# A change to a kernel

A Trainium2 kernel in raw Bass. Each change is traced through the code before it is run; then its result is given, and at the end why.

## The inputs

From the reference program:

~~~python
kernel_name = 'mk_decoder_preln_d2_seqx_r8_c05b1f'
~~~

The reference program's inputs, by name, type and shape:

~~~text
x: float32 [4, 256, 256]
ctx_512: float32 [4, 256, 64]
L0_attn_log_decay: float32 [16]
L0_attn_Wq: float32 [256, 256]
L0_attn_Wk: float32 [256, 256]
L0_attn_Wv: float32 [256, 256]
L0_attn_Wo: float32 [256, 256]
L0_attn_Wg1: float32 [256, 16]
L0_attn_Wg2: float32 [16, 256]
L0_attn_norm_w: float32 [256]
L0_xattn_W: float32 [1, 128]
L0_xattn_b: float32 [1]
L0_ffn_gate_w: float32 [16, 256]
L0_ffn_w1: float32 [16, 352, 256]
L0_ffn_w2: float32 [16, 256, 176]
L0_ffn_shared_w1: float32 [704, 256]
L0_ffn_shared_w2: float32 [256, 352]
L1_attn_wq: float32 [256, 256]
L1_attn_wk: float32 [256, 256]
L1_attn_wv: float32 [256, 256]
L1_attn_wo: float32 [256, 256]
L1_xattn_Wq: float32 [2048, 256]
L1_xattn_w_kc_q: float32 [16, 128, 192]
L1_xattn_w_kc_kv: float32 [16, 128, 64]
L1_xattn_W_qr: float32 [16, 192, 64]
L1_xattn_W_kr: float32 [16, 64, 64]
L1_xattn_Wo: float32 [256, 2048]
L1_ffn_gate_w: float32 [16, 256]
L1_ffn_w13: float32 [16, 352, 256]
L1_ffn_w2: float32 [16, 256, 176]
L1_ffn_sw13: float32 [704, 256]
L1_ffn_sw2: float32 [256, 352]
~~~

## The kernel

This version passes the check below. Parts that the changes do not touch are left out, as marked.

~~~python
from contextlib import ExitStack
import numpy as np
import concourse.bass as bass
from concourse import mybir
F32 = mybir.dt.float32
F32R = mybir.dt.float32r
BF16 = mybir.dt.bfloat16
ALU = mybir.AluOpType
ACT = mybir.ActivationFunctionType
AX = mybir.AxisListType.X
P = 128
D = 256
NB, SEQ = 4, 256
TILES = NB * SEQ // P
KD = D // P
HEADS, HD = 16, 16
EPS = 1e-5
NEG = -1e30
HALF = 512
# ... lines 20 to 23 left out
PACK = 4 * 128 + 256
RING = 5
LN_EXP = "natural_log_exp_and_others"
XH, XK, XQ, XR, XC = 16, 128, 192, 64, 64
# ... lines 28 to 30 left out
    at, n = {}, 0
    for name, width in (("wq", 4 * D), ("kcq", 4 * XQ), ("qrT", 2 * 4 * LO), ("krT", 4 * XC), ("kckv", 4 * XC), ("woT", 4 * D)):
        at[name] = (n, n + width)
# ... lines 34 to 37 left out
    at, n = {}, 0
    for name, width in (("cosq", 3 * 2 * SEQ), ("sinq", 3 * 2 * SEQ), ("coskv", SEQ), ("sinkv", SEQ)):
        at[name] = (n, n + width)
# ... lines 41 to 43 left out
def const_layout():
    at, n = {}, 0
    for name, width in (("ident", 128), ("dist", SEQ), ("causal", 128), ("even", 1), ("odd", 1), ("neg_qs", 128),
                        ("gmask", 6), ("even_s", 1), ("odd_s", 1), ("block_ones", 128),
                        ("cos", 2 * HD), ("sin", 2 * HD), ("expert_rows", 128)):
        at[name] = (n, n + width)
        n += width
# ... lines 51 to 56 stand in the diff
            return c.enter_context(nc.sbuf_tensor(name, shape, dt))
        def space(name, floats):
            sb(name, [P, floats], c=phase)
        def sem(name):
            return ctx.enter_context(nc.semaphore(name))
        ps = ctx.enter_context(nc.psum_tensor("ps", [P, 8, 512], F32))
        X = sb("X", [P, TILES, D])
        xn = sb("xn", [P, TILES, D])
# ... lines 65 to 71 left out
        identb = sb("identb", [P, 128], BF16)
        negqs = sb("negqs", [P, 128], BF16)
        def k(name):
            a, b = CONST[name]
            return cst[:, a:b]
        ident = k("ident")
        neg_qs = k("neg_qs")
# ... lines 79 to 90 left out
        phase = ExitStack()
        with phase:
# ... lines 93 to 95 left out
            P0 = sb("P0", [P, 2, HEADS, 256], c=phase)
            P1 = sb("P1", [P, 2, HEADS, 128], c=phase)
            sg = P0[:, 1, :, :].rearrange("p (n j a) q -> p n j (a q)", n=2, j=4)
            og = sb("og", [P, 2, 2, SEQ], c=phase)
            on = sb("on", [P, 2, SEQ], c=phase)
            with ExitStack() as layer0:
                xsig = sb("xsig", [P, TILES, SEQ], c=layer0)
                rrec = sb("rrec", [P, 2, SEQ], c=layer0)
                sq = sb("sq", [P, 512], c=layer0)
                rms = sb("rms", [P, 512], c=layer0)
                sgate = sb("sgate", [P, NB, 512], c=layer0)
# ... lines 107 to 117 left out
        phase = ExitStack()
        with phase:
            silu_g = sb("silu_g", [P, 2, HALF], c=phase)
            weighted_h = sb("weighted_h", [P, 2, HALF], c=phase)
            h_hi = sb("h_hi", [P, 2, HALF], F32R, c=phase)
            h_lo = sb("h_lo", [P, 2, HALF], F32R, c=phase)
# ... lines 124 to 126 left out
            wlo = sb("wlo", [P, RING, PACK], F32R, c=phase)
# ... lines 128 to 133 left out
            whi = sb("whi", [P, RING, PACK], F32R, c=phase)
            raw = sb("raw", [P, RING, PACK], c=phase)
# ... lines 136 to 138 left out
            nmx = sb("nmx", [P, TILES], c=phase)
            logits_s = sb("logits_s", [P, TILES, E], c=phase)
            exp_logits = sb("exp_logits", [P, TILES, E], c=phase)
            softmax_den = sb("softmax_den", [P, 2, TILES], c=phase)
            prob = sb("prob", [P, TILES, 18], c=phase)
# ... lines 144 to 149 stand in the diff
        with phase:
            merged_q = sb("merged_q", [P, GROUPS, KD, 2, 4 * LO], c=phase)
# ... lines 152 to 174 left out
        x_loaded = [sem(f"x_loaded{b}") for b in range(NB)]
        first_const, const_loaded = sem("first_const"), sem("const_loaded")
        wq_loaded, wkv_loaded, wg_loaded, wo_loaded, w1_loaded, xb_loaded, xb_b_loaded = map(
            sem, ("wq_loaded", "wkv_loaded", "wg_loaded", "wo_loaded", "w1_loaded", "xb_loaded", "xb_b_loaded"))
        x_done, x_part = sem("x_done"), sem("x_part")
        norm_stats, norm_var, norm_ln, norm_rstd, norm_done = map(sem, ("norm_stats", "norm_var", "norm_ln", "norm_rstd", "norm_done"))
        eps_ready = sem("eps_ready")
        setup_v = sem("setup_v")
# ... lines 183 to 189 stand in the diff
            sem, ("pe_s", "p_done", "max_done", "pe_ta", "ta_copied", "pe_tb", "tb_copied"))
        pe_o, og_ready, sq_ready, pe_ss, rms_ready, rec_ready, on_ready, pe_out = map(
            sem, ("pe_o", "og_ready", "sq_ready", "pe_ss", "rms_ready", "rec_ready", "on_ready", "pe_out"))
        pe_xb, pe_xa, xa_ready, xsig_ready, xsig_scaled, xb_part = map(sem, ("pe_xb", "pe_xa", "xa_ready", "xsig_ready", "xsig_scaled", "xb_part"))
        out_done = sem("out_done")
        wx_in = [sem(f"wx_in{u}") for u in range(2)]
        cx_in, kvc_in = sem("cx_in"), sem("kvc_in")
        (x_zeroed, kv_products, kv_rotated, pe_kv_tokens, kv_tokens_copied, pe_merged_q, merged_q_copied, pe_merged_s, merged_s_copied, pe_merged_o, merged_o_copied, pe_latent, rope_products, latent_rotated, pe_operand, operand_hi, pe_xscores, xmax_done,
         probs_scaled, pe_probs_t, probs_t_by_vector, probs_t_by_scalar, operand_lo, kv_hi, kv_lo, xprobs_done, pe_contexts, sums_inverted, contexts_copied, pe_xout) = map(sem, (
# ... lines 199 to 202 left out
        pe_ffn_xt, xt_hi, xt_lo, pe_logits, logits_copied, pe_logits_tok, logits_shifted, logits_exp, router_steps, pe_combine_t, combine_hi, combine_lo = map(
            sem, ("pe_ffn_xt", "xt_hi", "xt_lo", "pe_logits", "logits_copied", "pe_logits_tok", "logits_shifted", "logits_exp", "router_steps", "pe_combine_t", "combine_hi", "combine_lo"))
        router_w_in = sem("router_w_in")
        ffn_filled, expert_rows_ready, pe_row_shares, row_shares_copied = map(sem, ("ffn_filled", "expert_rows_ready", "pe_row_shares", "row_shares_copied"))
        raw_in = [[sem(f"raw_in{l}_{u}") for u in range(RING)] for l in range(2)]
        w_hi, w_lo = [[sem(f"{n}{l}") for l in range(2)] for n in ("w_hi", "w_lo")]
        pe_gate_part, pe_up_part, silu_done, gated, weighted, act_hi, act_lo, pe_down = [
            [sem(f"{n}{l}") for l in range(2)] for n in ("pe_gate_part", "pe_up_part", "silu_done", "gated", "weighted", "act_hi", "act_lo", "pe_down")]
        y_copied, pe_y_tokens = sem("y_copied"), sem("pe_y_tokens")
        block = ctx.enter_context(nc.Block())
        def router_base(l, hf):
            return 30 * l + (15 + 4 * l) * hf
# ... lines 215 to 221 stand in the diff
        def step_scores(n):
            return ps[:, 4 + 2 * (n % 2):6 + 2 * (n % 2), :]
# ... lines 224 to 230 stand in the diff
        PIECE_BANK = dict(x=2, q=0, k=2, v=0, g1=2, gate=0)
        XB_BANK = (1, 3)
# ... lines 233 to 259 left out
        def gate_bank(n):
            return 2 * (n - 1) if isinstance(n, int) and n in (1, 2) else 4
# ... lines 262 to 322 left out
        def _(v):
            def norm(n, b):
                norm_statistics(n, b)
                normalise(n, b)
            def norm_statistics(n, b):
# ... lines 328 to 340 left out
            def normalise(n, b):
                v.wait_ge(norm_rstd, norm_seq(n, b) + 1)
                for t in (2 * b, 2 * b + 1):
                    v.tensor_scalar(xn[:, t, :], X[:, t, :], mv[:, t, 0:1], rstd[:, t:t + 1],
                                    ALU.subtract, ALU.mult).then_inc(norm_done, 1)
            def flat(x):
                return x.rearrange("p m s -> p (m s)")
# ... lines 348 to 365 left out
            def scaled(l, b):
# ... lines 367 to 378 left out
            def add_out(l, b):
                v.wait_ge(pe_out, NB * l + b + 1)
                for t in range(2):
                    v.tensor_tensor(X[:, 2 * b + t, :], X[:, 2 * b + t, :], ps[:, out_bank(l, b), 256 * t:256 * t + 256], ALU.add).then_inc(
                        x_done if l else x_part, 1)
            def bilinear(b):
                for t in (2 * b, 2 * b + 1):
                    v.wait_ge(xb_part, t + 1)
                    v.wait_ge(norm_done, 2 * norm_seq(1, b) + t % 2 + 1)
                    v.scalar_tensor_tensor(X[:, t, :], xn[:, t, :], 1.0 - 0.6, xsig[:, t, :], ALU.mult, ALU.add).then_inc(x_done, 2)
            def decayed(n):
                v.wait_ge(pe_s, n + 1)
                b, half, k = n // 6, n // 3 % 2, n % 3
                if k == 0:
                    v.tensor_tensor(P1[:, b % 2, 8 * half:8 * half + 8, :], step_scores(n).rearrange("p i (h q) -> p (i h) q", h=4),
                                    DT[:, 8 * half:8 * half + 8, 0:128], ALU.mult).then_inc(p_done, 1)
                else:
                    v.tensor_tensor(by_group(P0, b, half, k - 1), step_scores(n).rearrange("p i (e q) -> p i e q", e=2),
                                    DT[:, 8 * half:8 * half + 8, :].rearrange("p (i m e) q -> p i m e q", i=2, m=2)[:, :, k - 1], ALU.mult).then_inc(p_done, 1)
            def row_max(n):
                v.wait_ge(pe_s, STEPS + n + 1)
# ... lines 400 to 402 left out
            def copy_transposed(n):
                v.wait_ge(pe_ta, n + 1)
                b, half, k = n // 6, n // 3 % 2, n % 3
                if k == 0:
                    v.tensor_copy(P0[:, b % 2, 8 * half:8 * half + 4, 0:128], ps[:, 2, :].rearrange("p (h q) -> p h q", h=4)).then_inc(ta_copied, 1)
# ... lines 408 to 460 stand in the diff
                        project1(b, j)
                for turn in range(HALVES + 4):
                    for k in range(3):
                        n = 3 * turn + k
                        if n < STEPS:
# ... lines 466 to 479 left out
                        if (turn, k) == (HALVES, 2):
                            normalise(4, 0)
                            normalise(4, 1)
                        if (turn, k) == (HALVES + 1, 1):
                            normalise(4, 2)
                normalise(4, NB - 1)
# ... lines 486 to 492 stand in the diff
            def weight_shared(l, n):
                v.wait_ge(silu_done[l], n + 1)
                weight(l, n, n, silu_g)
            def act_low(l, n, u):
                v.wait_ge(act_hi[l], n + 1)
                v.tensor_tensor(h_lo[:, u % 2, :], weighted_h[:, u % 2, :], h_hi[:, u % 2, :].bitcast(F32), ALU.subtract).then_inc(act_lo[l], 1)
            def combine_rest(l, hf):
                v.wait_ge(combine_hi, 2 * l + hf + 1)
# ... lines 501 to 509 stand in the diff
                for i, last in blocks(v):
                    for u in range(2 * RING):
                        n = i * (2 * RING) + u
                        if isinstance(n, int) and n < EARLY:
                            continue
                        slot, hf = half_chunk(i, last, u)
# ... lines 516 to 549 left out
            def router_maxima(l, hf):
                base = router_base(l, hf)
                half = slice(4 * hf, 4 * hf + 4)
                v.wait_ge(pe_logits_tok, 2 * l + hf + 1)
                lg = ps[:, router_bank(l, hf), 0:128].rearrange("p (t e) -> p t e", t=4)[:, :, 0:E]
                v.tensor_reduce(nmx[:, half], lg, AX, ALU.max, negate=True).then_inc(router_steps, 1)
                v.wait_ge(router_steps, base + 1)
                v.tensor_tensor(logits_s[:, half, :], lg, nmx[:, half].unsqueeze(2).to_broadcast([P, 4, E]), ALU.add).then_inc(logits_shifted, 1)
            def router_probabilities(l, hf):
# ... lines 559 to 567 left out
            def router_choice(l, hf):
# ... lines 569 to 579 left out
                v.tensor_tensor(comb[:, half, 0:E], prob[:, half, 0:E], left[:, half, 0:E], ALU.subtract).then_inc(router_steps, 1)
                v.wait_ge(router_steps, base + 15)
                if l == 1:
                    v.tensor_reduce(softmax_den[:, 0, half], comb[:, half, 0:E], AX, ALU.add).then_inc(router_steps, 1)
                    v.wait_ge(router_steps, base + 16)
                    v.tensor_scalar(softmax_den[:, 0, half], softmax_den[:, 0, half], 1e-20, None, ALU.add).then_inc(router_steps, 1)
                    v.wait_ge(router_steps, base + 17)
                    v.reciprocal(softmax_den[:, 1, half], softmax_den[:, 0, half]).then_inc(router_steps, 1)
                    v.wait_ge(router_steps, base + 18)
# ... lines 589 to 595 stand in the diff
                    n = 3 * w + j
                    v.wait_ge(pe_latent, n + 1)
                    if w >= 1:
                        v.wait_ge(latent_rotated, 2 * (n - 3) + 2)
                    v.tensor_tensor(r1[:, j, :], ps[:, n % 2, :], kx("cosq")[:, 512 * TILE_ORDER[j]:512 * TILE_ORDER[j] + 512], ALU.mult).then_inc(rope_products, 1)
                    v.tensor_tensor(r2[:, j, :], ps[:, n % 2, :], kx("sinq")[:, 512 * TILE_ORDER[j]:512 * TILE_ORDER[j] + 512], ALU.mult).then_inc(rope_products, 1)
                gm = k("gmask").rearrange("p (j e) -> p j e", j=3)
                for hg in range(GROUPS):
# ... lines 604 to 608 left out
                    for part in range(2):
                        v.wait_ge(pe_merged_s, 2 * hg + part + 1)
                        for piece, j, e in ((0, 0, 0), (0, 0, 1), (1, 1, 0), (2, 1, 1), (3, 2, 0), (3, 2, 1)):
                            col = XC * ((j + e) % 2)
# ... lines 613 to 701 left out
        def _(a):
            def norm(n, b):
                if n == 0 and b == 0:
                    a.wait_ge(eps_ready, 2)
                a.wait_ge(norm_var, 2 * norm_seq(n, b) + 2)
                a.activation(lnvar[:, 2 * b:2 * b + 2], mv[:, 2 * b:2 * b + 2, 1], ACT.Ln, bias=epsc[:, 0:1]).then_inc(norm_ln, 1)
                a.wait_ge(norm_ln, norm_seq(n, b) + 1)
                a.activation(rstd[:, 2 * b:2 * b + 2], lnvar[:, 2 * b:2 * b + 2], ACT.Exp, scale=-0.5).then_inc(norm_rstd, 1)
# ... lines 710 to 712 left out
            def transposed_tokens(i, b):
                a.wait_ge(pe_xt, i + 1)
                a.activation(xT4[:, :, b, :], ps[:, 7 if i >= NB else PIECE_BANK["x"], :].rearrange("p (k s) -> p k s", k=KD), ACT.Copy).then_inc(xt_ready, 1)
            def attention0():
# ... lines 717 to 726 left out
                values(0)
                gate_inner(0)
                transposed_tokens(1, 1)
                gate(0)
                a.preload_act_table_set(LN_EXP)
                norm(0, 2)
# ... lines 733 to 784 stand in the diff
                a.wait_ge(rms_ready, b + 1)
                a.activation(rrec[:, :, :].rearrange("p m s -> p (m s)"), rms[:, :], ACT.Exp, scale=-0.5).then_inc(rec_ready, 1)
            def queries(b):
                a.wait_ge(pe_q, b + 1)
                a.activation(qT[:, b].rearrange("p m s -> p (m s)"), ps[:, PIECE_BANK["q"], :], ACT.Silu).then_inc(q_ready, 1)
            def keys(b):
                a.wait_ge(pe_k, b + 1)
                a.activation(kE[:, b].rearrange("p m s -> p (m s)"), ps[:, PIECE_BANK["k"], :], ACT.Silu, scale=k("even")).then_inc(k_ready, 1)
                a.activation(kO[:, b].rearrange("p m s -> p (m s)"), ps[:, PIECE_BANK["k"], :], ACT.Silu, scale=k("odd")).then_inc(k_ready, 1)
            def values(b):
                a.wait_ge(pe_v, b + 1)
                if b == 0:
                    a.wait_ge(pad_ready, 1)
                for st in range(2):
                    a.activation(value_columns(2 * b + st), ps[:, PIECE_BANK["v"], 256 * st:256 * st + 256].rearrange("p (h e) -> p h e", h=HEADS), ACT.Silu).then_inc(v_ready, 1)
            def gate_inner(b):
                a.wait_ge(pe_g1, b + 1)
                a.activation(g1S[:, b, :], ps[0:HD, PIECE_BANK["g1"], 0:SEQ], ACT.Copy).then_inc(g1_ready, 1)
            def gate(b):
                a.wait_ge(pe_gate, b + 1)
                a.activation(sgate[:, b, :], ps[:, PIECE_BANK["gate"], :], ACT.Tanh, scale=0.5).then_inc(gate_ready, 1)
# ... lines 806 to 851 left out
            def probabilities(n):
# ... lines 853 to 863 left out
                last.then_inc(p_done, 1)
            def copy_transposed(n):
                a.wait_ge(pe_tb, n + 1)
                b, half, k = n // 6, n // 3 % 2, n % 3
                if k == 0:
                    a.activation(P0[:, b % 2, 8 * half + 4:8 * half + 8, 0:128], ps[:, 3, :].rearrange("p (h q) -> p h q", h=4), ACT.Copy).then_inc(tb_copied, 1)
                else:
# ... lines 871 to 881 stand in the diff
            def logit_exponentials(l, hf):
                a.wait_ge(logits_shifted, 2 * l + hf + 1)
                a.activation(exp_logits[:, 4 * hf:4 * hf + 4, :], logits_s[:, 4 * hf:4 * hf + 4, :], ACT.Exp).then_inc(logits_exp, 1)
            def spread_rows(l):
                a.activation(expert_rows[:, :], k("expert_rows")[0:64, :], ACT.Copy).then_inc(expert_rows_ready, 1)
            def silu(l, n, u):
                a.wait_ge(pe_gate_part[l], n + 1)
                a.activation(silu_g[:, u % 2, :], ps[:, gate_bank(n), :], ACT.Silu).then_inc(silu_done[l], 1)
            def act_high(l, n, u):
# ... lines 891 to 900 stand in the diff
                    for u in range(2 * RING):
                        n = i * (2 * RING) + u
                        if isinstance(n, int) and n < EARLY:
                            continue
                        silu(l, n, u)
                        act_high(l, n, u)
                        if isinstance(n, int) and n in (4, 6):
# ... lines 908 to 910 left out
                            a.activation(shares[0:E, hf, :], ps[0:E, 7, :], ACT.Copy).then_inc(combine_hi, 1)
# ... lines 912 to 1028 left out
        def _(pe):
            def mm(o, l, r, start, stop):
                return pe.matmul(o, l, r, start=start, stop=stop, skip_group_check=True)
            def transposed_tokens(l, b):
# ... lines 1033 to 1036 left out
                bank = 7 if l else PIECE_BANK["x"]
# ... lines 1038 to 1053 left out
            def gate(b):
                pe.wait_ge(g1_ready, b + 1)
                pe.wait_ge(v_ready, 2 * b + 2)
                for m in range(2):
                    last = mm(ps[:, PIECE_BANK["gate"], 256 * m:256 * m + 256], wg2[:, m, :], g1S[:, b, :], True, True)
                last.then_inc(pe_gate, 1)
            def gate_inner(b):
                pe.wait_ge(k_ready, 2 * b + 2)
                for kk in range(KD):
                    last = mm(ps[0:HD, PIECE_BANK["g1"], 0:SEQ], wg1[:, kk, :], xT4[:, kk, b, :], kk == 0, kk == KD - 1)
                last.then_inc(pe_g1, 1)
            def queries(b):
                pe.wait_ge(xt_ready, b + 1)
                if b >= 1:
                    pe.wait_ge(gate_ready, b)
                features(0, PIECE_BANK["q"], 0, b).then_inc(pe_q, 1)
            def keys(b):
                features(0, PIECE_BANK["k"], 1, b).then_inc(pe_k, 1)
            def values(b):
                pe.wait_ge(q_ready, b + 1)
                tokens(0, PIECE_BANK["v"], 2, b).then_inc(pe_v, 1)
            def links():
                for pair in range(2):
                    mm(ps[:, XB_BANK[pair], :], xb_w[:, 0:128], xb_c[:, 2 * pair:2 * pair + 2, :].rearrange("p b s -> p (b s)"), True, True).then_inc(pe_xb, 1)
            def link_rows():
                for t in range(TILES):
                    last = mm(ps[:, XA_BANK, t:t + 1], xb_c[:, t // 2, 128 * (t % 2):128 * (t % 2) + 128], xb_w[:, 128:129], True, True)
# ... lines 1081 to 1098 stand in the diff
                    pe.wait_ge(on_ready, 2 * (NB * l + b) + m + 1)
                    for t in range(2):
                        last = mm(ps[:, out_bank(l, b), 256 * t:256 * t + 256], on[:, m, 128 * t:128 * t + 128], wo[:, l, m, :], m + t == 0, m == 1)
                last.then_inc(pe_out, 1)
            def scores_by_key(n):
                b, half, k = n // 6, n // 3 % 2, n % 3
                if n >= 2:
                    pe.wait_ge(p_done, n - 1)
                heads = 4 if k == 0 else 2
                by_head = step_scores(n).rearrange("p i (h q) -> p i h q", h=heads)
                for h in range(heads):
                    m, e = divmod(h, 2) if k == 0 else (k - 1, h)
                    kk = (kE, kO)[e]
# ... lines 1112 to 1129 left out
            def scores_by_query(n):
# ... lines 1131 to 1137 left out
                for h in range(heads):
                    m, e = divmod(h, 2) if k == 0 else (k - 1, h)
                    kk = (kE, kO)[e]
# ... lines 1141 to 1160 left out
            def mixed_probabilities(b, quarter):
                st, m = divmod(quarter, 2)
# ... lines 1163 to 1183 left out
            def attention0():
# ... lines 1185 to 1190 left out
                queries(0)
                pe.wait_ge(wkv_loaded, 16)
                keys(0)
                values(0)
                pe.wait_ge(wg_loaded, 16 * 2)
                gate_inner(0)
# ... lines 1197 to 1258 stand in the diff
                y_tokens(0, 1)
                def query_or_key(b, j):
# ... lines 1261 to 1263 left out
                for b in range(NB):
# ... lines 1265 to 1267 left out
                    if b >= 1:
                        pe.wait_ge(v_ready, 2 * (NB + b))
# ... lines 1270 to 1311 left out
            def tokens_turned(l, hf):
                if (l, hf) == (0, 0):
                    pe.wait_ge(gate_ready, NB)
                if (l, hf) == (1, 0):
                    pe.wait_ge(rope_products, 6 * UNITS)
                if (l, hf) == (1, 1):
                    pe.wait_ge(logits_shifted, 2 * l + 1)
# ... lines 1319 to 1325 stand in the diff
                if hf:
                    pe.wait_ge(logits_shifted, 2 * l + 1)
                else:
                    pe.wait_ge(router_w_in, 16 * (l + 1))
                for kk in range(KD):
                    for part in range(2):
# ... lines 1332 to 1335 left out
            def logits_by_token(l, hf):
                pe.wait_ge(logits_copied, 2 * l + hf + 1)
                pe.transpose(ps[:, router_bank(l, hf), 0:128], logits_t[:, 128 * hf:128 * hf + 128], ident).then_inc(pe_logits_tok, 1)
            def combine_transposed(l, hf):
# ... lines 1340 to 1344 left out
                for t in range(4):
                    last = pe.transpose(ps[0:E, 7, 128 * t:128 * t + 128], comb[:, 4 * hf + t, :], ident)
                last.then_inc(pe_combine_t, 1)
            def shares_by_row(l, hf):
# ... lines 1349 to 1357 stand in the diff
                return last
            def gate_half(l, n, i, last, u):
                slot, hf = half_chunk(i, last, u)
# ... lines 1361 to 1387 stand in the diff
                        if isinstance(n, int) and n < EARLY - 1:
                            continue
                        if u < 2 * RING - 1:
                            gate_half(l, n + 1, i, last, u + 1)
                            if isinstance(n, int) and n == EARLY - 1:
# ... lines 1393 to 1414 left out
            def cross():
# ... lines 1416 to 1427 left out
                for hg in range(GROUPS):
                    slot = hg % 2
# ... lines 1430 to 1527 left out
                def output(w):
# ... lines 1529 to 1659 left out
def lay_out(i):
# ... lines 1661 to 1663 left out
    turn = np.arange(XC) ^ (XC // 2)
# ... lines 1665 to 1701 left out
~~~

## The check

Each version is built for the chip and then run in the instruction-level simulator with its race detector on. The run must end, and the outputs must be finite and agree with the reference within bounds. A version can fail by a data race, a semaphore race, a deadlock, NaN or inf, wrong values, a read of memory that it has not written, or a refusal by the build. The simulator fills memory that was never written with NaN and refuses most reads of bytes that still belong to an earlier tile. The race detector takes semaphore waits and drains, with what follows from them, as order. Queue order serves between TensorE's matmuls and transposes, except in the row-tile case below; on another engine it does not order a compute instruction's write after an earlier compute instruction's read, whatever the distance. It also counts as data races, when nothing orders them, two engines on one PSUM bank and 32-partition quadrant, reads included; two matmuls from different row tiles of one tiling mode into one bank and quadrant; and two Pool instructions in which different Q7 cores both read or both write the same 16 partitions, the cores being counted from each operand's start partition. A wait on an engine's compute instruction covers its earlier compute instructions. Most reads of SBUF or PSUM bytes last written under another tensor's name are refused, padding included.

## Change 1, to the kernel above

~~~diff
--- before.py
+++ after.py
@@ -51,6 +51,7 @@
     return at, n
 CONST, CONST_W = const_layout()
 CONST_FIRST = CONST["odd"][1]
+EARLY = 3
 def build(nc, d, out):
     with ExitStack() as ctx:
         def sb(name, shape, dt=F32, c=ctx):
@@ -144,6 +145,9 @@
             v8 = sb("v8", [P, TILES, 8], c=phase)
             left = sb("left", [P, TILES, 18], c=phase)
             comb = sb("comb", [P, TILES, E], c=phase)
+            whi_first = sb("whi_first", [P, EARLY, PACK], F32R, c=phase)
+        def high_weights(l, i, slot):
+            return whi_first if l == 0 and isinstance(i, int) and i == 0 and slot < EARLY else whi
         def token_half(part, kk, hf):
             return (xT_first, xT_second)[hf][:, part, kk, :]
         phase = ExitStack()
@@ -183,7 +187,7 @@
         dt_exp = sem("dt_exp")
         dt_ready = sem("dt_ready")
         pe_xt, xt_ready, pe_q, pe_k, pe_v, pe_g1, pe_gate, pe_f = map(sem, ("pe_xt", "xt_ready", "pe_q", "pe_k", "pe_v", "pe_g1", "pe_gate", "pe_f"))
-        g1_ready, gate_ready, q_ready, k_ready, v_ready = map(sem, ("g1_ready", "gate_ready", "q_ready", "k_ready", "v_ready"))
+        g1_ready, gate_ready, q_ready, k_ready, v_ready, pe_last_p0 = map(sem, ("g1_ready", "gate_ready", "q_ready", "k_ready", "v_ready", "pe_last_p0"))
         spread_ready = sem("spread_ready")
         rope_done, q_sum, k_sum, pe_turn = map(sem, ("rope_done", "q_sum", "k_sum", "pe_turn"))
         pe_s, p_done, max_done, pe_ta, ta_copied, pe_tb, tb_copied = map(
@@ -215,7 +219,6 @@
         def router_bank(l, hf):
             return 1 if l == 1 and hf == 0 else 7
         FIRST_ORDER = ((0, 0), (1, 0), (2, 0), (0, 1), (1, 1), (2, 1), (3, 0), (4, 0), (3, 1), (4, 1))
-        EARLY = 3
         SHARED_N = 2 * SHARED_CHUNKS
         HALVES = 2 * NB
         STEPS = 3 * HALVES
@@ -224,7 +227,9 @@
         def by_group(tile, b, half, m):
             return tile[:, b % 2, 8 * half:8 * half + 8, :].rearrange("p (i m e) q -> p i m e q", i=2, m=2)[:, :, m]
         def value_bank(l, b):
-            return 0 if l else 1
+            return 0 if l or b == NB - 1 else 1
+        def token_bank(l, hf, kk):
+            return 1 if (l, hf, kk) == (0, 0, 0) else 2 * kk + hf
         RECIPROCAL_BANK = 1
         def rope_bank(b, j):
             return 4 * ((b + 1) % 2) + j
@@ -408,53 +413,67 @@
                 else:
                     v.tensor_copy(by_group(P0, b, half, k - 1)[:, :, :, 128:256], ps[:, 2, :].rearrange("p (i e q) -> p i e q", i=2, e=2)).then_inc(ta_copied, 1)
             def attention0():
-                for turn in range(HALVES + 4):
-                    b = turn // 2 - 1
-                    if turn < 2:
+                for n in range(STEPS):
+                    turn, k = divmod(n, 3)
+                    b, at = turn // 2 - 1, (turn % 2, k)
+                    if n in (0, 3):
                         v.wait_ge(dt_ready, turn + 1)
-                    for k in range(3):
-                        n = 3 * turn + k
-                        if n < STEPS:
-                            decayed(n)
-                        if n == 1:
-                            normalise(0, 2)
-                            normalise(0, 3)
-                        if n == 3:
-                            v.wait_ge(const_loaded, 16)
-                            v.tensor_copy(identb[:, :], ident).then_inc(setup_v, 1)
-                            v.tensor_copy(negqs[:, :], neg_qs).then_inc(setup_v, 1)
-                        at = (turn % 2, k)
-                        if at == (0, 1) and 2 <= b <= NB + 1:
-                            normalise(2, b - 2)
-                        if at == (0, 1) and 1 <= b <= NB:
-                            scaled(0, b - 1)
-                        if at == (0, 1) and b == NB - 1:
-                            for c in range(EARLY):
-                                split_lo(0, c, c)
-                        if at == (0, 1) and b == NB:
-                            weight_shared(0, 0)
-                            router_probabilities(0, 0)
-                            act_low(0, 0, 0)
-                        if at == (1, 0) and 1 <= b <= NB:
-                            add_out(0, b - 1)
-                            norm_statistics(1, b - 1)
-                        if at == (1, 0) and b == NB:
-                            weight_shared(0, 1)
-                        if at == (1, 1) and 0 <= b < NB:
-                            v.wait_ge(pe_o, b + 1)
-                            v.wait_ge(gate_ready, b + 1)
-                            v.scalar_tensor_tensor(flat(og[:, b % 2]), sgate[:, b, :], 1.0, ps[:, value_bank(0, b), :], ALU.add, ALU.mult).then_inc(og_ready, 1)
-                        if at == (1, 1) and b == NB - 1:
-                            tokens_low(0, 0)
-                        if at == (1, 2) and 1 <= b <= NB:
-                            normalise(1, b - 1)
-                            bilinear(b - 1)
-                            norm_statistics(2, b - 1)
-                        if at == (1, 2) and b == NB - 1:
-                            router_maxima(0, 0)
-                        if at == (1, 2) and b == NB:
-                            act_low(0, 1, 1)
+                    decayed(n)
+                    if n == 1:
+                        normalise(0, 2)
+                        normalise(0, 3)
+                    if n == 3:
+                        v.wait_ge(const_loaded, 16)
+                        v.tensor_copy(identb[:, :], ident).then_inc(setup_v, 1)
+                        v.tensor_copy(negqs[:, :], neg_qs).then_inc(setup_v, 1)
+                    if at == (0, 1) and b >= 2:
+                        normalise(2, b - 2)
+                    if at == (0, 1) and b >= 1:
+                        scaled(0, b - 1)
+                    if at == (0, 2) and b == NB - 2:
+                        v.wait_ge(pe_last_p0, 1)
+                        split_lo(0, 0, 0)
+                        split_lo(0, 1, 1)
+                    if at == (1, 0) and b == NB - 2:
+                        gated_values(b)
+                    if at == (1, 0) and b >= 1:
+                        add_out(0, b - 1)
+                        norm_statistics(1, b - 1)
+                    if at == (1, 1) and 0 <= b < NB - 2:
+                        gated_values(b)
+                    if at == (1, 2) and 1 <= b < NB - 2:
+                        blocks_output(b - 1)
+                scaled(0, NB - 2)
+                blocks_output(NB - 3)
+                gated_values(NB - 1)
+                normalise(2, NB - 3)
+                add_out(0, NB - 2)
+                norm_statistics(1, NB - 2)
+                split_lo(0, 2, 2)
+                tokens_low(0, 0)
+                scaled(0, NB - 1)
+                blocks_output(NB - 2)
+                router_maxima(0, 0)
+                normalise(2, NB - 2)
+                add_out(0, NB - 1)
+                norm_statistics(1, NB - 1)
+                blocks_output(NB - 1)
                 normalise(2, NB - 1)
+                weight_shared(0, 0)
+                tokens_low(0, 1)
+                weight_shared(0, 1)
+                router_probabilities(0, 0)
+                act_low(0, 0, 0)
+                router_choice(0, 0)
+                act_low(0, 1, 1)
+            def gated_values(b):
+                v.wait_ge(pe_o, b + 1)
+                v.wait_ge(gate_ready, b + 1)
+                v.scalar_tensor_tensor(flat(og[:, b % 2]), sgate[:, b, :], 1.0, ps[:, value_bank(0, b), :], ALU.add, ALU.mult).then_inc(og_ready, 1)
+            def blocks_output(b):
+                normalise(1, b)
+                bilinear(b)
+                norm_statistics(2, b)
             def attention1():
                 for b in range(NB - 1):
                     for j in range(2):
@@ -486,7 +505,7 @@
             def tokens_low(l, hf):
                 for kk in range(KD):
                     v.wait_ge(xt_hi, 4 * l + 2 * hf + kk + 1)
-                    v.tensor_tensor(token_half(1, kk, hf), ps[:, 2 * kk + hf, :], token_half(0, kk, hf).bitcast(F32), ALU.subtract).then_inc(xt_lo, 1)
+                    v.tensor_tensor(token_half(1, kk, hf), ps[:, token_bank(l, hf, kk), :], token_half(0, kk, hf).bitcast(F32), ALU.subtract).then_inc(xt_lo, 1)
             def weight(l, n, u, gate):
                 v.wait_ge(pe_up_part[l], n + 1)
                 v.tensor_tensor(weighted_h[:, u % 2, :], ps[:, 5 + u % 2, :], gate[:, u % 2, :], ALU.mult).then_inc(weighted[l], 1)
@@ -501,9 +520,6 @@
                 v.tensor_tensor(shares[32:32 + E, hf, :], ps[0:E, 7, :], shares[0:E, hf, :].bitcast(F32), ALU.subtract).then_inc(combine_lo, 1)
             def experts(l):
                 weight_shared(l, 2)
-                if l == 0:
-                    tokens_low(0, 1)
-                    router_choice(0, 0)
                 act_low(l, 2, 2)
                 split_lo(l, 3, 3)
                 router_maxima(l, 1)
@@ -589,7 +605,7 @@
                     v.tensor_tensor(comb[:, half, 0:E], comb[:, half, 0:E], softmax_den[:, 1, half].unsqueeze(2).to_broadcast([P, 4, E]), ALU.mult).then_inc(router_steps, 1)
             def split_lo(l, c, slot):
                 v.wait_ge(w_hi[l], c + 1)
-                v.tensor_tensor(wlo[:, slot, :], raw[:, slot, :], whi[:, slot, :].bitcast(F32), ALU.subtract).then_inc(w_lo[l], 1)
+                v.tensor_tensor(wlo[:, slot, :], raw[:, slot, :], high_weights(l, c // RING if isinstance(c, int) else c, slot)[:, slot, :].bitcast(F32), ALU.subtract).then_inc(w_lo[l], 1)
             def cross():
                 v.wait_ge(x_done, 8 * 4)
                 def rope(w, j):
@@ -733,52 +749,57 @@
                 norm(0, 3)
                 decay(range(4, 8))
                 decay(range(12, 16))
-                for period in range(NB + 3):
+                for period in range(NB):
                     b, c = period - 1, period + 1
-                    if 1 <= b <= NB:
-                        if c <= NB:
-                            a.preload_act_table_set(LN_EXP)
+                    if b >= 1:
+                        a.preload_act_table_set(LN_EXP)
                         root(b - 1)
                     if b >= 2:
                         norm(2, b - 2)
-                    if b == NB - 1:
-                        a.wait_ge(p_done, STEPS)
+                    if c == NB:
                         for c_ in range(EARLY):
                             split_hi(0, c_, c_, 0)
-                        spread_rows(0)
-                        tokens_high(0, 0)
-                    if b == NB:
-                        logit_exponentials(0, 0)
-                        silu(0, 0, 0)
-                        silu(0, 1, 1)
-                        act_high(0, 0, 0)
-                        silu(0, 2, 2)
-                        a.preload_act_table_set(LN_EXP)
-                    if c < NB:
+                        squares(b)
+                        norm(1, b - 1)
+                    else:
                         queries(c)
                         keys(c)
                         if period == 0:
                             links(0)
                         gate_inner(c)
-                    if 1 <= b <= NB:
-                        if c < NB:
+                        if b >= 1:
                             a.preload_act_table_set(LN_EXP)
-                        norm(1, b - 1)
-                    if b == NB:
-                        act_high(0, 1, 1)
-                    if c < NB:
+                            norm(1, b - 1)
                         values(c)
-                    if 0 <= b < NB:
-                        a.wait_ge(og_ready, b + 1)
-                        a.activation(sq[:, :], og[:, b % 2].rearrange("p m s -> p (m s)"), ACT.Square).then_inc(sq_ready, 1)
-                    if b == NB - 1:
-                        copy_logits(0, 0)
-                    if c < NB:
+                        if b >= 0:
+                            squares(b)
                         if c + 1 < NB:
                             transposed_tokens(c + 1, c + 1)
                         gate(c)
                         if period == 0:
                             links(1)
+                root(NB - 2)
+                spread_rows(0)
+                norm(2, NB - 3)
+                squares(NB - 1)
+                tokens_high(0, 0)
+                norm(1, NB - 2)
+                root(NB - 1)
+                copy_logits(0, 0)
+                norm(2, NB - 2)
+                logit_exponentials(0, 0)
+                norm(1, NB - 1)
+                norm(2, NB - 1)
+                silu(0, 0, 0)
+                tokens_high(0, 1)
+                silu(0, 1, 1)
+                act_high(0, 0, 0)
+                silu(0, 2, 2)
+                copy_logits(0, 1)
+                act_high(0, 1, 1)
+            def squares(b):
+                a.wait_ge(og_ready, b + 1)
+                a.activation(sq[:, :], og[:, b % 2].rearrange("p m s -> p (m s)"), ACT.Square).then_inc(sq_ready, 1)
             def root(b):
                 a.wait_ge(pe_ss, b + 1)
                 a.activation(rms[:, :], ps[:, value_bank(0, b), :], ACT.Ln, bias=eps4[:, 0:1], scale=1.0 / HD).then_inc(rms_ready, 1)
@@ -871,11 +892,11 @@
                     a.activation(by_group(P1, b, half, k - 1), ps[:, 3, :].rearrange("p (i e q) -> p i e q", i=2, e=2), ACT.Copy).then_inc(tb_copied, 1)
             def split_hi(l, c, slot, turn):
                 a.wait_ge(raw_in[l][slot], 16 * (turn + 1))
-                a.activation(whi[:, slot, :], raw[:, slot, :], ACT.Copy).then_inc(w_hi[l], 1)
+                a.activation(high_weights(l, c // RING if isinstance(c, int) else c, slot)[:, slot, :], raw[:, slot, :], ACT.Copy).then_inc(w_hi[l], 1)
             def tokens_high(l, hf):
                 for kk in range(KD):
                     a.wait_ge(pe_ffn_xt, 4 * l + 2 * hf + kk + 1)
-                    a.activation(token_half(0, kk, hf), ps[:, 2 * kk + hf, :], ACT.Copy).then_inc(xt_hi, 1)
+                    a.activation(token_half(0, kk, hf), ps[:, token_bank(l, hf, kk), :], ACT.Copy).then_inc(xt_hi, 1)
             def copy_logits(l, hf):
                 a.wait_ge(pe_logits, 2 * l + hf + 1)
                 a.activation(logits_t[:, 128 * hf:128 * hf + 128], ps[:, router_bank(l, hf), 256:384], ACT.Copy).then_inc(logits_copied, 1)
@@ -891,10 +912,8 @@
                 a.wait_ge(weighted[l], n + 1)
                 a.activation(h_hi[:, u % 2, :], weighted_h[:, u % 2, :], ACT.Copy).then_inc(act_hi[l], 1)
             def experts(l):
+                a.wait_ge(pe_down[l], 1)
                 act_high(l, 2, 2)
-                if l == 0:
-                    tokens_high(0, 1)
-                    copy_logits(0, 1)
                 split_hi(l, 3, 3, 0)
                 logit_exponentials(l, 1)
                 for i, last in blocks(a):
@@ -1081,18 +1100,26 @@
                 last.then_inc(pe_xa, 1)
             def mixed_values(b, quarter):
                 st, m = divmod(quarter, 2)
-                if quarter == 0:
-                    pe.wait_ge(p_done, 6 * b + 6)
+                order = (2, 3, 0, 1) if b == NB - 1 else (0, 1, 2, 3)
+                if quarter == order[0]:
                     pe.wait_ge(v_ready, 2 * b + 2)
                     if b == 0:
                         pe.wait_ge(xsig_ready, TILES // 2)
+                    elif b == NB - 1:
+                        pe.wait_ge(gate_ready, NB)
                     else:
                         pe.wait_ge(rms_ready, b)
+                if b == NB - 1:
+                    pe.wait_ge(p_done, 6 * b + (5, 6, 4, 4)[quarter])
+                elif quarter == 0:
+                    pe.wait_ge(p_done, 6 * b + 6)
                 for e in range(2):
                     for g in range(4):
                         last = mm(ps[32 * g:32 * g + 32, value_bank(0, b), 256 * m + 128 * st:256 * m + 256], value_weights(2 * b + st, m, g, e),
-                                  (P0 if st == 0 else P1)[:, b % 2, 4 * g + 2 * m + e, :], st + m + e == 0, st + e == 2)
-                if quarter == 3:
+                                  (P0 if st == 0 else P1)[:, b % 2, 4 * g + 2 * m + e, :], quarter == order[0] and e == 0, quarter in order[2:] and e == 1)
+                if (b, quarter) == (NB - 2, 1):
+                    last.then_inc(pe_last_p0, 1)
+                if quarter == order[3]:
                     last.then_inc(pe_o, 1)
             def output(l, b):
                 for m in range(2):
@@ -1197,62 +1224,67 @@
                 pe.wait_ge(g1_ready, 1)
                 transposed_tokens(0, 1)
                 gate(0)
-                for turn in range(HALVES + 4):
-                    b, c = turn // 2 - 1, turn // 2 + 1
-                    for k_ in range(3):
-                        n, at = 3 * turn + k_, (turn % 2, k_)
-                        if n < STEPS:
-                            if n % 6 == 0:
-                                pe.wait_ge(q_ready, turn // 2 + 1)
-                                pe.wait_ge(k_ready, 2 * (turn // 2) + 2)
-                            if n == 1:
-                                pe.wait_ge(xa_ready, 1)
-                            scores_by_key(n)
-                        if c < NB and at == (0, 0):
-                            queries(c)
-                        if c < NB and at == (0, 1):
-                            keys(c)
-                        if 0 <= b < NB and at in ((0, 1), (0, 2)):
-                            mixed_values(b, k_ - 1)
-                        if 1 <= b <= NB and at == (0, 2):
-                            if b == 1:
-                                pe.wait_ge(wo_loaded, 16 * 2)
-                                pe.wait_ge(xsig_ready, TILES)
-                            else:
-                                pe.wait_ge(x_part, 2 * (b - 1))
-                            output(0, b - 1)
-                        if b == NB - 1 and at == (0, 2):
-                            tokens_turned(0, 0)
-                        if b == NB and at == (0, 2):
-                            up_half(0, 1, 0, False, 1)
-                            down_half(0, 0, 0, False, 0)
-                            up_half(0, 2, 0, False, 2)
-                            down_half(0, 1, 0, False, 1)
-                        if 0 <= b < NB and at == (1, 0):
-                            mixed_values(b, 2)
-                            mixed_values(b, 3)
-                        if b == NB - 1 and at == (1, 0):
-                            router_logits(0, 0)
-                            gate_half(0, 0, 0, False, 0)
-                        if c < NB and at == (1, 0):
-                            gate_inner(c)
-                        if c < NB and at == (1, 1):
-                            values(c)
-                        if c + 1 < NB and at == (1, 2):
-                            pe.wait_ge(g1_ready, c + 1)
-                            transposed_tokens(0, c + 1)
-                        if 0 <= b < NB and at == (1, 2):
-                            if b == 0:
-                                pe.wait_ge(const_loaded, 16)
-                            pe.wait_ge(sq_ready, b + 1)
-                            mm(ps[:, value_bank(0, b), :], k("block_ones"), sq[:, :], True, True).then_inc(pe_ss, 1)
-                        if b == NB - 1 and at == (1, 2):
-                            logits_by_token(0, 0)
-                            up_half(0, 0, 0, False, 0)
-                            gate_half(0, 1, 0, False, 1)
-                            gate_half(0, 2, 0, False, 2)
-                        if c < NB and at == (1, 2):
-                            gate(c)
+                for n in range(STEPS):
+                    turn, k_ = divmod(n, 3)
+                    b, c, at = turn // 2 - 1, turn // 2 + 1, (turn % 2, k_)
+                    if n % 6 == 0:
+                        pe.wait_ge(q_ready, turn // 2 + 1)
+                        pe.wait_ge(k_ready, 2 * (turn // 2) + 2)
+                    if n == 1:
+                        pe.wait_ge(xa_ready, 1)
+                    scores_by_key(n)
+                    if c < NB and at == (0, 0):
+                        queries(c)
+                    if c < NB and at == (0, 1):
+                        keys(c)
+                    if b >= 0 and at in ((0, 1), (0, 2)):
+                        mixed_values(b, k_ - 1)
+                    if b >= 1 and at == (0, 2):
+                        output0(b - 1)
+                    if b >= 0 and at == (1, 0):
+                        mixed_values(b, 2)
+                        mixed_values(b, 3)
+                    if c < NB and at == (1, 0):
+                        gate_inner(c)
+                    if c < NB and at == (1, 1):
+                        values(c)
+                    if c + 1 < NB and at == (1, 2):
+                        pe.wait_ge(g1_ready, c + 1)
+                        transposed_tokens(0, c + 1)
+                    if b >= 0 and at == (1, 2):
+                        sums_of_squares(b)
+                    if c < NB and at == (1, 2):
+                        gate(c)
+                for quarter in (2, 3, 0, 1):
+                    mixed_values(NB - 1, quarter)
+                output0(NB - 2)
+                tokens_turned(0, 0)
+                sums_of_squares(NB - 1)
+                gate_half(0, 0, 0, False, 0)
+                router_logits(0, 0)
+                output0(NB - 1)
+                logits_by_token(0, 0)
+                up_half(0, 0, 0, False, 0)
+                gate_half(0, 1, 0, False, 1)
+                gate_half(0, 2, 0, False, 2)
+                tokens_turned(0, 1)
+                up_half(0, 1, 0, False, 1)
+                up_half(0, 2, 0, False, 2)
+                router_logits(0, 1)
+                down_half(0, 0, 0, False, 0)
+                down_half(0, 1, 0, False, 1)
+            def output0(b):
+                if b == 0:
+                    pe.wait_ge(wo_loaded, 16 * 2)
+                    pe.wait_ge(xsig_ready, TILES)
+                else:
+                    pe.wait_ge(x_part, 2 * b)
+                output(0, b)
+            def sums_of_squares(b):
+                if b == 0:
+                    pe.wait_ge(const_loaded, 16)
+                pe.wait_ge(sq_ready, b + 1)
+                mm(ps[:, value_bank(0, b), :], k("block_ones"), sq[:, :], True, True).then_inc(pe_ss, 1)
             def attention1():
                 pe.wait_ge(w1_loaded, 16)
                 transposed_tokens(1, 0)
@@ -1319,7 +1351,7 @@
                 for kk in range(KD):
                     for t in range(4):
                         pe.wait_ge(norm_done, 2 * norm_seq(2 + 3 * l, 2 * hf + t // 2) + t % 2 + 1)
-                        last = pe.transpose(ps[:, 2 * kk + hf, 128 * t:128 * t + 128], xn[:, 4 * hf + t, 128 * kk:128 * kk + 128], ident)
+                        last = pe.transpose(ps[:, token_bank(l, hf, kk), 128 * t:128 * t + 128], xn[:, 4 * hf + t, 128 * kk:128 * kk + 128], ident)
                     last.then_inc(pe_ffn_xt, 1)
             def router_logits(l, hf):
                 pe.wait_ge(xt_lo, 4 * l + 2 * hf + 2)
@@ -1349,9 +1381,11 @@
                 pe.wait_ge(combine_lo, 2 * l + hf + 1)
                 pe.wait_ge(expert_rows_ready, l + 1)
                 mm(ps[:, 7, :], expert_rows[:, :], shares[:, hf, :], True, True).then_inc(pe_row_shares, 1)
-            def three(bank, slot, col, hf):
+            def three(bank, high, slot, col, hf, low_tokens=0):
                 first = True
-                for w, part in ((whi, 0), (wlo, 0), (whi, 1)):
+                for w, part in ((high, 0), (wlo, 0), (high, 1)):
+                    if part and low_tokens:
+                        pe.wait_ge(xt_lo, low_tokens)
                     for kk in range(KD):
                         last = mm(ps[:, bank, :], w[:, slot, col + 128 * kk:col + 128 * kk + 128], token_half(part, kk, hf), first, False)
                         first = False
@@ -1361,27 +1395,27 @@
                 pe.wait_ge(w_lo[l], i * RING + slot + 1)
                 if not isinstance(n, int) or n >= EARLY:
                     pe.wait_ge(silu_done[l], n)
-                three(gate_bank(n), slot, 0, hf).then_inc(pe_gate_part[l], 1)
+                if l == 0 and isinstance(n, int) and n == 0:
+                    pe.wait_ge(xt_hi, 2)
+                three(gate_bank(n), high_weights(l, i, slot), slot, 0, hf, 2 if l == 0 and isinstance(n, int) and n == 0 else 0).then_inc(pe_gate_part[l], 1)
             def up_half(l, n, i, last, u):
                 slot, hf = half_chunk(i, last, u)
                 if not isinstance(n, int) or n > 1:
                     pe.wait_ge(weighted[l], n - 1)
-                three(5 + u % 2, slot, 256, hf).then_inc(pe_up_part[l], 1)
+                three(5 + u % 2, high_weights(l, i, slot), slot, 256, hf).then_inc(pe_up_part[l], 1)
             def down_half(l, n, i, last, u):
                 slot, hf = half_chunk(i, last, u)
                 if isinstance(n, int) and n == 0:
                     pe.wait_ge(silu_done[l], EARLY)
                 pe.wait_ge(act_lo[l], n + 1)
+                high = high_weights(l, i, slot)
                 for mt in range(2):
                     first = isinstance(n, int) and n in (0, EARLY)
-                    for w, x in ((whi, h_hi), (wlo, h_hi), (whi, h_lo)):
+                    for w, x in ((high, h_hi), (wlo, h_hi), (high, h_lo)):
                         done = mm(ps[:, 2 * mt + hf, :], w[:, slot, 512 + 128 * mt:640 + 128 * mt], x[:, u % 2, :], first, False)
                         first = False
                 done.then_inc(pe_down[l], 1)
             def experts(l):
-                if l == 0:
-                    tokens_turned(0, 1)
-                    router_logits(0, 1)
                 for i, last in blocks(pe):
                     for u in range(2 * RING):
                         n = i * (2 * RING) + u
~~~

### Trace

1. Hunks, in order.
- `EARLY = 3` moves to module level.
- `whi_first` [P, 3, PACK] F32R is added (3*768*4 = 9216 bytes per partition), with a selector `high_weights`.
- Semaphore `pe_last_p0` is added.
- `value_bank(0, 3)` becomes 0, and `token_bank(0,0,0)` becomes bank 1.
- Vector `attention0` becomes a loop over 24 steps with a straight tail. `tokens_low(0,1)` and `router_choice(0,0)` leave `experts`.
- `split_lo` and `split_hi` select the weight tensor.
- Scalar `attention0` gets four periods and a tail, and loses `a.wait_ge(p_done, STEPS)`. `experts` gains `a.wait_ge(pe_down[l], 1)`.
- PE `mixed_values` gets a new quarter order for b=3. `attention0` gets a tail, `three` takes `high`, and up 2 now comes before down 0.

2. Norm order. `norm_seq` is unprinted and unchanged, so do the three engines keep the old sequence?
- The old vector order was (1,0),(2,0),(1,1),(2,1),(1,2),(2,2),(1,3),(2,3).
- In the new loop, turn 5 k=2 gives `blocks_output(0)`, and turn 6 k=1 gives `normalise(2,0)`. The tail gives (1,1),(2,1),(1,2),(2,2),(1,3),(2,3).
- Statistics run (1,0),(2,0),(1,1),(2,1),(1,2),(2,2),(1,3),(2,3).
- Scalar: period 2 does norm(1,0), period 3 does norm(2,0) and norm(1,1), and the tail does (2,1),(1,2),(2,2),(1,3),(2,3).
All three agree with the old order.

3. `mixed_values(3)`, order 2,3,0,1. `P1` is written at n=18 and n=21, so p_done 22 suffices, and quarters 2 and 3 wait for 18+4. Quarter 0 needs n=22 and waits for 23. Quarter 1 needs n=23 and waits for 24.
Accumulation: quarter 2 starts on columns 128:256. The Trainium skill's PSUM page says the first matmul clears the written-bits of the whole bank on its quadrants. Quarter 3 therefore overwrites 384:512. Quarter 0 overwrites 0:128 and adds on 128:256, and quarter 1 does likewise in its half. The sums are right.

4. Bank 0 for b=3. Its earlier user is gate(3), read by the scalar `gate`; `pe.wait_ge(gate_ready, NB)` closes that. `sums_of_squares(3)` writes bank 0 after the `gated_values(3)` read, through sq_ready 4. `root(3)` reads bank 0, and `gate_half(0,1)` overwrites it with gate_bank(1)=0. Between them `output0(3)` waits on on_ready, which comes from `scaled(0,3)` after rec_ready 4, which is after the Ln. Ordered.

5. Bank 1. `tokens_turned(0,0)` writes it, and `root(2)` reads it. PE `output0(2)` comes first and waits for `scaled(0,2)`, which needs rec_ready 3. `tokens_turned(0,1)` writes bank 1 again. `router_logits(0,0)` earlier waited for xt_lo 2, which follows both copies. Bank 3 is written by kk=1 after norm_done of (2,3), itself after `add_out(0,3)`. Bank 2 (token kk=1, then gate 2) is closed by the same xt_lo 2.
Banks 4 to 7 pass from scores to gate, up and router. `mixed_values(3,1)` waited for p_done 24, so every decayed read is over.

6. Could the loop's end deadlock? Vector n=20 waits `pe_last_p0`, signalled by PE after scores(20) and mixed(2,1), which need p_done 19 and 18. It then waits w_hi 1 and 2. Scalar period 3 runs `root(1)`, norm(2,0) and three `split_hi` before `squares(2)`, so w_hi does not depend on the waiter. `raw_in` is fed from DMA code left out; whether that waits on a late signal cannot be read.
n=21: `gated_values(2)` needs pe_o 3, whose PE work needs `output0(1)`. That uses on_ready from `scaled(0,1)` at n=19 and x_part 2. Then `add_out(0,1)` gets pe_out 2. The loop clears.

7. The tail.
- Vector `scaled(0,2)` waits for scalar `root(2)`, which waits for pe_ss 3, issued at n=23 after sq_ready 3.
- `gated_values(3)` gets pe_o 4. `normalise(2,1)` is served by scalar norm(2,1). `add_out(0,2)` is served by `output0(2)` with x_part 4.
- `tokens_low(0,0)` needs scalar `squares(3)`, then `tokens_high(0,0)`.
- Scalar norm(1,2) needs stats(1,2), which precede it on vector. `root(3)` needs PE sums(3). Then come `scaled(0,3)`, `output0(3)` with x_part 6, and logits copied, transposed and `router_maxima(0,0)`.
- logit_exponentials, norm(1,3) and norm(2,3) follow. `weight_shared(0,0)` takes silu 1 and up 1. `tokens_turned(0,1)` feeds `tokens_high(0,1)` and then `tokens_low(0,1)`.
- up 2 needs weighted 1. `router_logits(0,1)` needs xt_lo 4 and logits_shifted 1. down 0 needs silu_done 3 and act_lo 1; down 1 needs act_lo 2.
- Scalar `copy_logits(0,1)` precedes `act_high(0,1,1)` and needs only pe_logits 2, issued before down 0. No cycle.

8. Single buffers. `rrec` and `rms` rewritten by `root(3)`: pe_ss 4 follows PE's wait on on_ready of `scaled(0,2)`. `sq` rewritten by `squares(3)`: og_ready 4 follows pe_o 4, which follows sums(2). `on` rewritten by `scaled(0,3)`: `add_out(0,2)` waited for pe_out 3. `og[:, 1]` rewritten at b=3: pe_o 4 follows `output0(1)`.

9. up 2 now precedes down 0, so pe_up_part 3 no longer covers act_lo 1. Does `weight_shared(0,2)` overwrite `weighted_h[:, 0]` while `act_low(0,0,0)` still reads it? The queue alone does not order a vector write after an earlier vector read. `router_choice(0,0)` stands between them and ends with `v.wait_ge(router_steps, base + 15)`, a wait on a later vector instruction, which covers the read.
`h_hi[:, 0]`: scalar `act_high(0,2,2)` follows `a.wait_ge(pe_down[l], 1)`. `h_lo[:, 0]`: `act_low(0,2,2)` waits act_hi 3, hence that same wait. `silu_g[:, 0]`: `silu(0,2,2)` follows `act_high(0,0,0)`, which waited for weighted 1. `weighted_h[:, 1]` is next written after down 1 in PE order, and down 1 waited for act_lo 2.
For l=1, pe_down[1] comes from down 0, whose needs do not include `act_high(1,2,2)`; its place is in lines left out.

10. Weight selection. FIRST_ORDER gives slots 0..2 with half 0 for n=0..2, and the same slots with half 1 for n=3..5, all with i=0, so readers take `whi_first`. `split_hi` and `split_lo` use c // RING = 0 for c=0..2. Later blocks, symbolic i and layer 1 fall to `whi`. Writer and reader names agree. `gate_half(0,0)` waits xt_hi 2 and w_lo 1, then xt_lo 2 before the low tokens.

11. Early writes over the attention phase. `wlo` slots 0 and 1 are written after `pe_last_p0`, raised on the last read of `P0[:, 0]` (b=2, quarter 1). Slot 2 follows pe_o 4. `spread_rows(0)` now follows pe_ss 3 only, which implies p_done 22. Where `expert_rows`, `whi_first` and `wlo` lie against `P0`, `P1` and layer 0 depends on space lines left out, so neither an overlap nor a total can be formed.

12. Forecast. Every printed dependency closes. The riskiest new access is the rewrite of `weighted_h[:, 0]`, closed by `v.wait_ge(router_steps, base + 15)`. What remains is the unseen address layout (a data race) and the unseen raw loads. A pass is expected.

Verdict before the run: it passes the check (chance of passing: 77 in 100).

### Result

The version passed the check. It also gave the right result on a Trainium2 chip.

## Why change 1 passed

A near version failed with a data race:

~~~text
RaceCondition: Single-core race (core 0)
WRITE(h_hi) without proper synchronization with prior op READ(h_hi) which is PE instruction #456, but this WRITE is only synchronized with PE instructions through #451.
Prior Instruction I-4346 :  PE Matmult out=[dt.float32@ps_set+1024:[[4096, 128], [1, 512]]] in=[dt.float32r@h_hi_set:[[1024, 128], [1, 512]], dt.float32r@wlo_set+640:[[3840, 128], [1, 128]]] start_tensor_calc=False stop_tensor_calc=False tile_size=(128, 128) tile_position=(0, 0) 
[cut]
~~~

From that version to this one:

~~~diff
--- before.py
+++ after.py
@@ -913,4 +913,5 @@
                 a.activation(h_hi[:, u % 2, :], weighted_h[:, u % 2, :], ACT.Copy).then_inc(act_hi[l], 1)
             def experts(l):
+                a.wait_ge(pe_down[l], 1)
                 act_high(l, 2, 2)
                 split_hi(l, 3, 3, 0)
~~~

Change 1 issues `up_half(0, 2, 0, False, 2)` before `down_half(0, 0, 0, False, 0)`. Earlier, down 0 stood first, so pe_up_part 3, and through it weighted 3, covered down 0's reads of `h_hi[:, 0]`. In the new order pe_up_part 3 covers only work up to up 2, and `copy_logits(0, 1)` waits for pe_logits 2, also issued before down 0. `act_high(0, 2, 2)` rewrites `h_hi[:, 0]` (u % 2 = 0), so it needs its own order. `a.wait_ge(pe_down[l], 1)` gives it: `done.then_inc(pe_down[l], 1)` sits on down 0's last matmul.

The near version lacks that one line. Its message fits down 0: output at element 1024 is bank 2, that is `2 * mt + hf` with mt = 1, hf = 0; `wlo` at 640 is slot 0, column 512 + 128; `h_hi` is read from its start. That is the fifth of down 0's six matmuls. The cover ends at #451, five before #456, likely just ahead of down 0. The writer is likely `act_high(0, 2, 2)`, as the part of the message shown names no writing instruction.

Rule, from the check: only semaphore waits, drains and what follows from them order engines. The version shown also ran right on the chip; no chip run of the near one is shown.

The trace in hindsight. The forecast was right. Step 9 decided it: it saw that pe_up_part 3 no longer covers act_lo 1, for which down 0 waits, and closed `h_hi[:, 0]` with `a.wait_ge(pe_down[l], 1)`, the line the near version lacks. Step 12 ranked `weighted_h[:, 0]` as riskiest, though the recorded failure is on `h_hi`. Step 6 (raw loads), step 9 (layer 1) and step 11 (addresses of `whi_first`, `wlo`, `expert_rows`) rested on left-out lines; the pass settles these doubts for this version under the check, without showing which unseen line does it.

To carry over. When a change moves one matmul group ahead of another on TensorE, list each buffer the delayed group reads and check that the next writer's wait still covers those reads; a semaphore from the group moved forward no longer does.
